# A change to a kernel

A Trainium2 kernel in raw Bass. Each change is traced through the code before it is run; then its result is given, and at the end why.

## The inputs

From the reference program:

~~~python
kernel_name = 'mk_xattn_ffn_d2_seqx_r8_4cc5ed'
~~~

The reference program's inputs, by name, type and shape:

~~~text
x: float32 [32, 128, 128]
ctx_1024: float32 [32, 128, 128]
mask_BxSxS2_ik1: int32 [32, 128, 128]
L0_xattn_Wq: float32 [128, 128]
L0_xattn_Wk: float32 [128, 128]
L0_xattn_Wv: float32 [128, 128]
L0_xattn_Wo: float32 [128, 128]
L0_ffn_W1: float32 [512, 128]
L0_ffn_b1: float32 [512]
L0_ffn_W2: float32 [128, 512]
L0_ffn_b2: float32 [128]
L1_xattn_Wq: float32 [128, 128]
L1_xattn_bq: float32 [128]
L1_xattn_Wk: float32 [32, 128]
L1_xattn_bk: float32 [32]
L1_xattn_Wv: float32 [32, 128]
L1_xattn_bv: float32 [32]
L1_xattn_Wo: float32 [128, 128]
L1_xattn_bo: float32 [128]
L1_xattn_ln_g: float32 [128]
L1_xattn_ln_b: float32 [128]
L1_ffn_wg_red: float32 [16, 128]
L1_ffn_wg: float32 [8, 16]
L1_ffn_w1: float32 [8, 128, 512]
L1_ffn_b1: float32 [8, 512]
L1_ffn_w2: float32 [8, 512, 128]
L1_ffn_b2: float32 [8, 128]
~~~

## The kernel

This version passes the check below. Parts that the changes do not touch are left out, as marked.

~~~python
# ... lines 1 to 4 stand in the diff
ALU = mybir.AluOpType
ACT = mybir.ActivationFunctionType
AX = mybir.AxisListType
F32 = mybir.dt.float32
BF16 = mybir.dt.bfloat16
F16 = mybir.dt.float16
I32 = mybir.dt.int32
B, S, D = 32, 128, 128
HEADS, DK = 16, 8
KV1 = 4
FF = 512
FC = FF // 128
EXPERTS, GATE = 8, 16
QUARTERS = 4
HQ = HEADS // QUARTERS
PAIR = 2 * S
PAIRS = B // 2
BODY = 6
AHEAD = 8
START = -4
# ... lines 25 to 39 left out
RW = 2 * D + 4
SCORE_AT, TOKEN_AT = 2 * D, 2 * D + 1
# ... lines 42 to 46 left out
BIG_ROUND = 12582912.0
def build(nc, a, out):
    ctx = ExitStack()
    with ctx:
        def sb(name, shape, dt=F32):
            return ctx.enter_context(nc.sbuf_tensor(name, shape, dt))
        sems = {}
        def sem(name):
            if name not in sems:
                sems[name] = ctx.enter_context(nc.semaphore(name))
            return sems[name]
        def count(value):
            return max(value, 0) if isinstance(value, int) else value
        SCORE = ctx.enter_context(nc.psum_tensor("score", [128, 2, 512], F32))
        SCORET = ctx.enter_context(nc.psum_tensor("scoreT", [128, 2, 512], F32))
        bank = [SCORE[:, 0, :], SCORE[:, 1, :], SCORET[:, 0, :], SCORET[:, 1, :]]
        bank += [ctx.enter_context(nc.psum_tensor(f"bank{i}", [128, 512], F32)) for i in range(4, 8)]
        PVOUT = bank[4]
        MAXT = bank[7][:, 256:320].bitcast(BF16)
        XNT, VAL = bank[5][:, 0:PAIR], bank[5][:, PAIR:2 * PAIR]
# ... lines 67 to 72 stand in the diff
        eyeb = sb("eyeb", [128, 128], BF16)
        ones = sb("ones", [128, 128])
        warm = sb("warm", [128, 1])
        negI = sb("negI", [128, 128], BF16)
        upper = sb("upper", [128, 128], BF16)
# ... lines 78 to 83 left out
        W1O = sb("W1O", [128, 128])
        W1G = sb("W1G", [128, 128])
        lnb = sb("lnb", [128, 128])
        cols = sb("cols", [128, 8])
        rowsb = sb("rowsb", [128, 3, 128])
        F1 = sb("F1", [128, FF])
# ... lines 90 to 93 left out
        wgr = sb("wgr", [EXPERTS, GATE])
        M1 = sb("M1", [128, EXPERTS, FF])
# ... lines 96 to 104 left out
        powers = sb("powers", [128, 9])
# ... lines 106 to 111 left out
        rest = [sb(f"rest{i}", [128, PAIR]) for i in range(2)]
# ... lines 113 to 134 left out
        qred = sb("qred", [128, 2])
        qgam = sb("qgam", [128, 2])
# ... lines 137 to 156 left out
        wgn = sb("wgn", [EXPERTS, 3])
        wgs = sb("wgs", [EXPERTS, 2, GATE])
# ... lines 159 to 174 left out
        nothing = blank[:, 0, 0:PAIR // 2].bitcast(BF16)
# ... lines 176 to 181 left out
        before = sb("before", [128, 128], BF16)
# ... lines 183 to 218 left out
        def body_loop(eng, step, first=-AHEAD, before=None):
            for t in range(first, BODY):
                run(step, t)
            with eng.Fori(1, NB) as i:
                body["i"] = i
                for j in range(BODY):
                    step(i * BODY + j, j)
            for t in range(NB * BODY, B + 3):
                if before and t in before:
                    before[t]()
                run(step, t)
        def every_pair(step):
            for p in range(PAIRS):
                step(p, p % 2)
        def pair_loop(eng, step):
            for p in range(2):
                step(p, p)
            with eng.Fori(1, (PAIRS - EARLY) // 2) as i:
                for b in range(2):
                    step(i * 2 + b, b)
            for p in range(PAIRS - EARLY, PAIRS):
                step(p, p % 2)
# ... lines 241 to 263 left out
        def _(sp):
            def load_x_chunk(c):
                w = B // X_CHUNKS
                sp.dma_start(X[:, c * w:(c + 1) * w, :], xd[:, c * w:(c + 1) * w, :]).then_inc(sem(f"x_loaded{c}"), 16)
# ... lines 268 to 330 left out
            body_loop(sp, step, START)
# ... lines 332 to 334 left out
            sp.dma_start(rows_d[0:DUMMIES * 128, 0:2 * D].rearrange("(n p) w -> p n w", p=128),
                         zero.unsqueeze(1).broadcast_to([128, DUMMIES, 2 * D])).then_inc(sem("rows_blank"), 16)
            sp.dma_start(rows_d[0:DUMMIES * 128, 2 * D:RW], a["tails"][0:DUMMIES * 128]).then_inc(sem("rows_blank"), 16)
            sp.dma_start(blank[:, :, 2 * D:RW], a["tails"][DUMMIES * 128:].rearrange("(e p) w -> p e w", p=128)
                         ).then_inc(sem("tails_loaded"), 16)
            body_loop(sp, attention(1))
# ... lines 341 to 347 left out
            def load_xn(j, r, row):
                sp.wait_ge(sem("b_transposed"), count(j - TURNS + 1))
                sp.dma_start(XA[r], rows_d[bass.ds(row, 128), 0:D]).then_inc(sem(f"xa_loaded{r}"), 16)
            def load_x(j, r, row):
                sp.wait_ge(sem("b_y_ready"), count(j - TURNS + 1))
                sp.wait_ge(sem("b_numbered"), count(j - TURNS + 1))
                sp.dma_start(XB[r], rows_d[bass.ds(row, 128), D:RW]).then_inc(sem(f"xb_loaded{r}"), 16)
# ... lines 355 to 366 left out
                if not isinstance(j, int) or 0 <= j + 1 < BLOCKS:
                    load_x(j + 1, (r + 1) % TURNS, rows[(r + 1) % TURNS])
            block_loop(sp, step, -TURNS, BLOCKS)
        @block.tensor
# ... lines 371 to 380 stand in the diff
                m = n_kv * DK
                NORM = (2, 4)[L]
                WQ, WK, WV, WO = ((W0[:, 0, :], W0[:, 2, :], W0[:, 4, :], W0[:, 5, :]) if L == 0 else
                                  (W1Q[:], W1K[:], W1V[:], W1O[:]))
# ... lines 385 to 435 left out
                def scores(t, half, k):
# ... lines 437 to 444 left out
                    pe.wait_ge(sem("maxima"), count(2 * (t + T0) + half))
# ... lines 446 to 456 left out
                def scoresT(t, half, k):
# ... lines 458 to 462 left out
                    pe.wait_ge(sem("exp_done"), count(2 * (t + T0) + half))
# ... lines 464 to 484 left out
                def pv(t, half, k):
# ... lines 486 to 490 left out
                    pe.wait_ge(sem("exp_done"), 2 * (t + T0) + half + 1)
# ... lines 492 to 510 left out
                def max_transpose(t):
                    pe.wait_ge(sem("attn_added"), count((t + T0) - 3))
# ... lines 513 to 552 left out
            def ffn(early):
                def transposes(p, b):
                    if is_pair(p):
                        pe.wait_ge(sem("f_xn_ready"), 2 * p + 2)
                        pe.wait_ge(sem("f_xnT_ready"), count(p - 1))
                        for h in range(2):
                            mm = nc.tensor.transpose(bank[b][:, h * S:(h + 1) * S], fxn[:, b, h, :], eye[:])
                        mm.then_inc(sem("f_transposed"), 1)
                def up(p, b):
                    if is_pair(p):
                        pe.wait_ge(sem("f_xnT_ready"), p + 1)
                        for c in range(FC):
                            if c % 2 == 0:
                                pe.wait_ge(sem("f_relu"), count(FC * (p - 1) + c + 2))
                            mm = nc.tensor.matmul(bank[2 + c // 2][:, c % 2 * PAIR:(c % 2 + 1) * PAIR], F1[:, c * 128:(c + 1) * 128],
                                                  fxnT[:, b, :], start=True, stop=True)
                            if c % 2 == 1:
                                mm.then_inc(sem("f_up"), 1)
                def down(p, b):
                    pe.wait_ge(sem("f_relu"), FC * (p + 1))
                    for h in range(2):
                        pe.wait_ge(sem("f_added"), count(2 * p + h - 1))
                        for c in range(FC):
                            mm = nc.tensor.matmul(bank[(4, 7)[h]][:, 0:128], hT[:, b, c, h * S:(h + 1) * S], F2[:, c, :],
                                                  start=(c == 0), stop=(c == FC - 1))
                        mm.then_inc(sem("f_down"), 1)
                def step(p, b):
                    transposes(p + 2, b)
# ... lines 581 to 594 stand in the diff
                    pe.wait_ge(sem("m_xn_dve"), 3 * (g + 1))
                    pe.wait_ge(sem("m_xn_act"), g + 1)
                    pe.wait_ge(sem("m_xT_ready"), count(g - 1))
                    for h in range(4):
                        mm = nc.tensor.transpose(bank[g % 2][:, h * S:(h + 1) * S], XR[:, 4 * g + h, 0:D], eye[:])
                    mm.then_inc(sem("m_transposed"), 1)
                def reduced(g):
                    pe.wait_ge(sem("m_xT_ready"), g + 1)
                    pe.wait_ge(sem("m_reduced_read"), count(g - 1))
                    nc.tensor.matmul(bank[2 + g % 2][0:GATE, :], WG[:], mxT[g % 2], start=True, stop=True
                                     ).then_inc(sem("m_reduced"), 1)
                def logits(g):
                    pe.wait_ge(sem("m_reduced_read"), g + 1)
                    pe.wait_ge(sem("logits_centred"), count(g - 1))
                    for h in range(4):
                        mm = nc.tensor.matmul(bank[4 + g % 2][:, h * EXPERTS:(h + 1) * EXPERTS],
                                              xrT[g % 2][:, h * S:(h + 1) * S], wgT[:], start=True, stop=True)
                    mm.then_inc(sem("m_logits"), 1)
                def ranks(g):
                    pe.wait_ge(sem("chosen_ready"), g + 1)
                    pe.wait_ge(sem("ranks_read"), count(g - 1))
                    o = bank[6 + g % 2][:, 0:4 * EXPERTS]
# ... lines 617 to 639 left out
                nc.tensor.matmul(bank[6][:, 0:EXPERTS], onesb[:], sums[:, G - 1, :], start=True, stop=True).then_inc(sem("counted"), 1)
            def experts():
                def step(j, r, turn):
                    n1, n2 = (r + 1) % TURNS, (r + 2) % TURNS
                    if not isinstance(j, int) or j + 2 < BLOCKS:
                        pe.wait_ge(sem(f"xa_loaded{n2}"), 16 * (turn + (r + 2) // TURNS))
                        pe.wait_ge(sem("b_xT_ready"), count(j + 2))
                        nc.tensor.transpose(bank[0][:, 0:128], XA[n2], eye[:]).then_inc(sem("b_transposed"), 1)
                    if not isinstance(j, int) or 0 <= j + 1 < BLOCKS:
# ... lines 649 to 651 left out
                        for c in range(FC):
                            mm = nc.tensor.matmul(bank[1 + n1][:, c * 128:(c + 1) * 128], W1e[n1][:, c * 128:(c + 1) * 128], bxT[n1],
                                                  start=True, stop=True)
                        mm.then_inc(sem("b_up"), 1)
                    if not isinstance(j, int) or 0 <= j < BLOCKS:
                        e = pe.value_load(expert[0:1, bass.ds(j, 1)], min_val=0, max_val=EXPERTS - 1)
                        pe.wait_ge(sem("b_y_ready"), count(j + 1 - TURNS))
                        nc.tensor.matmul(bank[4 + r][:, 0:D], thrice[:], bpieces[:, bass.ds(e, 1), :].rearrange("p o n -> p (o n)"),
                                         start=True, stop=False)
                        pe.wait_ge(sem("b_gelu"), count(j + 1))
                        for c in range(FC):
                            mm = nc.tensor.matmul(bank[4 + r][:, 0:D], bhT[r][:, c * 128:(c + 1) * 128],
                                                  M2[:, bass.ds(e, 1), c:c + 1, :].rearrange("p o c n -> p (o c n)"),
                                                  start=False, stop=(c == FC - 1))
                        mm.then_inc(sem("b_down"), 1)
                pe.wait_ge(sem("biases_cut"), 1)
                block_loop(pe, step, -2, BLOCKS)
            step = attention(0)
# ... lines 670 to 683 stand in the diff
            body_loop(pe, early, EARLY - AHEAD)
            gate()
            experts()
        @block.scalar
        def _(act):
            act.wait_ge(sem("ones_set"), 1)
            nc.scalar.activation(warm[:], ones[:, 0:1], ACT.Exp).then_inc(sem("warm"), 1)
            def attention(L):
                T0, P0 = L * B, L * PAIRS
                def evac_xnT(k):
                    p = pair(k)
                    if is_pair(p):
                        act.wait_ge(sem("xn_transposed"), p + P0 + 1)
                        act.wait_ge(sem("q_projected"), count(p + P0))
                        nc.scalar.copy(xnT[:], XNT).then_inc(sem("xnT_ready"), 1)
# ... lines 699 to 725 left out
                def exps(t, half):
                    if is_batch(t):
                        act.wait_ge(sem("scoresT_ready"), 2 * (t + T0) + half + 1)
                        act.wait_ge(sem("pv_done"), count(2 * (t + T0) + half - 1))
                        nc.scalar.activation(P32[:, half * 2:half * 2 + 2, :], SCORET[:], ACT.Exp, scale=SCALE).then_inc(sem("exp_done"), 1)
# ... lines 731 to 747 left out
                def normalise(k):
                    p = pair(k)
                    if is_pair(p):
                        if L == 0:
                            group = next(g for g, (_, end) in enumerate(GROUPS) if 2 * p < end) if isinstance(p, int) else len(GROUPS) - 1
                            act.wait_ge(sem("shifted0"), 2 * group + 2)
                        else:
                            act.wait_ge(sem("shifted1"), p + 1)
                        act.wait_ge(sem("xn_transposed"), count(p + P0))
                        for i in range(2):
                            x = X[:, 2 * p + i, :] if isinstance(p, int) else X[:, bass.ds(p * 2 + i, 1), :].rearrange("p o d -> p (o d)")
                            at = slice(2 * p + i, 2 * p + i + 1) if isinstance(p, int) else bass.ds(p * 2 + i, 1)
                            nc.scalar.activation(xn[:, i, :], x, ACT.Identity, bias=xsh[:, at], scale=xrs[:, at]
                                                 ).then_inc(sem("xn_ready"), 1)
                def step(t, j):
# ... lines 763 to 778 left out
                    if j % 2 == 0:
                        normalise(j + 8)
                    else:
                        evac_xnT(j + 7)
                return step
            def ffn(early):
                def evac_xnT(p, b):
                    if is_pair(p):
                        act.wait_ge(sem("f_transposed"), p + 1)
                        act.wait_ge(sem("f_up"), count(2 * (p - 1)))
                        nc.scalar.copy(fxnT[:, b, :], bank[b][:, 0:PAIR]).then_inc(sem("f_xnT_ready"), 1)
                def relus(p, b):
                    if is_pair(p):
                        for c in range(FC):
                            act.wait_ge(sem("f_up"), 2 * p + c // 2 + 1)
                            act.wait_ge(sem("f_down"), count(2 * (p - 1)))
                            nc.scalar.activation(hT[:, b, c, :], bank[2 + c // 2][:, c % 2 * PAIR:(c % 2 + 1) * PAIR], ACT.Relu,
                                                 bias=F1b[:, c:c + 1]).then_inc(sem("f_relu"), 1)
                def step(p, b):
# ... lines 798 to 807 stand in the diff
                    t = 4 * g + 3
                    nc.scalar.activation(XR[:, t, 0:D], X[:, t, :], ACT.Identity, bias=mshift[:, t:t + 1], scale=mrstd[:, t:t + 1]
                                         ).then_inc(sem("m_xn_act"), 1)
                act.wait_ge(sem("m_shifted"), 1)
                normalise(0)
                for g in range(G + 4):
# ... lines 814 to 817 left out
                    if g + 1 < G:
                        normalise(g + 1)
                    if g < G:
                        act.wait_ge(sem("m_transposed"), g + 1)
                        act.wait_ge(sem("m_reduced"), count(g - 1))
                        nc.scalar.copy(mxT[g % 2], bank[g % 2][:]).then_inc(sem("m_xT_ready"), 1)
                    if 1 <= g <= G:
                        act.wait_ge(sem("m_reduced"), g)
                        act.wait_ge(sem("m_logits"), count(g - 2))
                        nc.scalar.copy(xrT[(g - 1) % 2][:], bank[2 + (g - 1) % 2][0:GATE, :]).then_inc(sem("m_reduced_read"), 1)
            def experts():
                def step(j, r, turn):
                    n1, n2 = (r + 1) % TURNS, (r + 2) % TURNS
                    if not isinstance(j, int) or j + 2 < BLOCKS:
                        act.wait_ge(sem("b_transposed"), count(j + 3))
                        nc.scalar.copy(bxT[n2], bank[0][:, 0:128]).then_inc(sem("b_xT_ready"), 1)
                    if not isinstance(j, int) or 0 <= j + 1 < BLOCKS:
                        act.wait_ge(sem("b_up"), count(j + 2))
                        for c in range(FC):
                            ins = nc.scalar.activation(bhT[n1][:, c * 128:(c + 1) * 128], bank[1 + n1][:, c * 128:(c + 1) * 128],
                                                       ACT.Gelu, bias=b1e[n1][:, c:c + 1])
                        ins.then_inc(sem("b_gelu"), 1)
                nc.scalar.activation(warm[:], ones[:, 0:1], ACT.Gelu).then_inc(sem("warm"), 1)
                block_loop(act, step, -2, BLOCKS)
            step = attention(0)
# ... lines 843 to 851 stand in the diff
        @block.gpsimd
        def _(pool):
            nc.gpsimd.memset(powers[:, 0:4], -0.5).then_inc(sem("powers_set"), 1)
            nc.gpsimd.memset(powers[:, 4:5], 0.5).then_inc(sem("powers_set"), 1)
            nc.gpsimd.memset(powers[:, 5:9], LN_EPS).then_inc(sem("powers_set"), 1)
# ... lines 857 to 862 left out
            def rstd_of(name, index, n, mv_, rs_, depth=1):
                pool.wait_ge(sem(name + "_stats"), count(2 * n * (index + 1)))
                pool.wait_ge(sem(name), count(n * (index + 1 - depth)))
                nc.gpsimd.tensor_tensor(rs_, mv_[:, :, 1:2].rearrange("p n o -> p (n o)"), powers[:, 5:5 + n], ALU.add).then_inc(sem(name + "_rstd"), 1)
                pool.wait_ge(sem(name + "_rstd"), 2 * index + 1)
                nc.gpsimd.tensor_tensor(rs_, rs_, powers[:, 0:n], ALU.pow).then_inc(sem(name + "_rstd"), 1)
            def x_shift(name, tiles, n, index):
                nc.gpsimd.tensor_tensor(xrs[:, tiles], xmv[:, tiles, 1], powers[:, 5:6].broadcast_to([128, n]), ALU.add
                                        ).then_inc(sem(name + "_rstd"), 1)
                pool.wait_ge(sem(name + "_rstd"), 3 * index + 1)
                nc.gpsimd.tensor_tensor(xrs[:, tiles], xrs[:, tiles], powers[:, 0:1].broadcast_to([128, n]), ALU.pow
                                        ).then_inc(sem(name + "_rstd"), 1)
                pool.wait_ge(sem(name + "_rstd"), 3 * index + 2)
                nc.gpsimd.tensor_tensor(xsh[:, tiles], xmv[:, tiles, 0], xrs[:, tiles], ALU.mult).then_inc(sem(name + "_rstd"), 1)
                pool.wait_ge(sem(name + "_rstd"), 3 * index + 3)
                nc.gpsimd.tensor_tensor(xsh[:, tiles], zero[:, 0:n], xsh[:, tiles], ALU.subtract).then_inc(sem(name), 2)
# ... lines 879 to 882 left out
            def attention(L):
                T0, P0 = L * B, L * PAIRS
                def whole(k, which):
                    p = pair(k)
                    if is_pair(p):
# ... lines 888 to 890 left out
                        nc.gpsimd.tensor_tensor(full[which][:], rotA[which][:], rotB[which][:], ALU.add).then_inc(sem(f"{nm}_full"), 1)
                def cut(k, which):
                    p = pair(k)
                    if is_pair(p):
                        nm = "qk"[which]
                        m = 128 if L == 0 or which == 0 else KV1 * DK
                        h, f, r, pc = (piece[which][0:m, 0, :], full[which][0:m, :], rest[which][0:m, :], piece[which])
                        pool.wait_ge(sem(f"{nm}_high"), p + P0 + 1)
                        nc.gpsimd.tensor_tensor(pc[0:m, 1, :], f, h, ALU.subtract).then_inc(sem(f"{nm}_pieces"), 1)
                        nc.gpsimd.tensor_tensor(r, f, h, ALU.subtract).then_inc(sem(f"{nm}_pieces"), 1)
                        pool.wait_ge(sem(f"{nm}_pieces"), 3 * (p + P0) + 2)
                        nc.gpsimd.tensor_tensor(pc[0:m, 2, :], r, pc[0:m, 1, :], ALU.subtract).then_inc(sem(f"{nm}_pieces"), 1)
                def split_max(t, k):
                    if is_batch(t):
                        nm = negmax[:, k % 2]
                        pool.wait_ge(sem("maxima"), 2 * (t + T0) + 2)
                        pool.wait_ge(sem("negmax_transposed"), count(t + T0))
                        nc.gpsimd.tensor_tensor(negp[:, :, 0, :], nm, zero[:, 0:HEADS].rearrange("p (r h) -> p r h", r=2), ALU.add).then_inc(sem("negmax_split"), 1)
                        pool.wait_ge(sem("negmax_split"), 4 * (t + T0) + 1)
                        nc.gpsimd.tensor_tensor(negrest[:], nm, negp[:, :, 0, :], ALU.subtract).then_inc(sem("negmax_split"), 1)
                        nc.gpsimd.tensor_tensor(negp[:, :, 1, :], nm, negp[:, :, 0, :], ALU.subtract).then_inc(sem("negmax_split"), 1)
                        pool.wait_ge(sem("negmax_split"), 4 * (t + T0) + 3)
                        nc.gpsimd.tensor_tensor(negp[:, :, 2, :], negrest[:], negp[:, :, 1, :], ALU.subtract).then_inc(sem("negmax_split"), 1)
                def out_rstd(t, k):
                    if is_batch(t):
                        o = orstd[:, k % BODY:k % BODY + 1]
                        pool.wait_ge(sem("out_norm1"), 4 * t + 4)
                        pool.wait_ge(sem("attn_added"), count(t + B + 1 - BODY))
                        nc.gpsimd.tensor_tensor(o, omv[:, k % BODY, 1:2], powers[:, 5:6], ALU.add).then_inc(sem("out_rstd"), 1)
                        pool.wait_ge(sem("out_rstd"), 2 * t + 1)
                        nc.gpsimd.tensor_tensor(o, o, powers[:, 0:1], ALU.pow).then_inc(sem("out_rstd"), 1)
                def add_bias(k):
                    p = pair(k)
                    if is_pair(p):
                        pool.wait_ge(sem("xn_ready"), 2 * (p + P0) + 2)
                        x = X[:, 2 * p:2 * p + 2, :] if isinstance(p, int) else X[:, bass.ds(p * 2, 2), :]
                        nc.gpsimd.tensor_tensor(x, x, rowsb[:, 1:2, :].broadcast_to([128, 2, 128]), ALU.add).then_inc(sem("x_biased"), 1)
# ... lines 928 to 944 left out
                nc.gpsimd.memset(Qs[i][:], 0.0).then_inc(sem("stacks_cleared"), 1)
            for t in range(-AHEAD, START):
                if t > -AHEAD:
                    x_group(t + AHEAD)
# ... lines 949 to 957 stand in the diff
                    rstd_of("f_xn_ready", p, 2, fmv[:, b], frstd[:, b], 2)
            def ffn_bias(p):
                if is_pair(p):
                    pool.wait_ge(sem("f_xn_ready"), 2 * p + 2)
                    x = X[:, 2 * p:2 * p + 2, :] if isinstance(p, int) else X[:, bass.ds(p * 2, 2), :]
                    nc.gpsimd.tensor_tensor(x, x, rowsb[:, 2:3, :].broadcast_to([128, 2, 128]), ALU.add).then_inc(sem("f_biased"), 1)
            def ffn_step(p, b):
                ffn_rstd(p + 4, b)
                ffn_bias(p + 2)
                if b == 1:
# ... lines 968 to 977 stand in the diff
            body_loop(pool, early, EARLY - AHEAD)
            pool.wait_ge(sem("m_stats"), 2 * B)
            nc.gpsimd.tensor_tensor(mrstd[:], mmv[:, :, 1], powers[:, 5:6].broadcast_to([128, B]), ALU.add).then_inc(sem("m_rstd"), 1)
            pool.wait_ge(sem("m_rstd"), 1)
            nc.gpsimd.tensor_tensor(mrstd[:], mrstd[:], powers[:, 0:1].broadcast_to([128, B]), ALU.pow).then_inc(sem("m_rstd"), 1)
# ... lines 983 to 989 left out
            def step(j, r, turn):
# ... lines 991 to 993 left out
                nc.gpsimd.tensor_copy(by[r].bitcast(I32)[:, D:D + 1], XB[r].bitcast(I32)[:, TOKEN_AT - D:TOKEN_AT - D + 1]
# ... lines 995 to 998 left out
                at_ = by[r].bitcast(I32)[:, D:D + 1]
                nc.gpsimd.indirect_dma_start(out=out, out_offset=bass.IndirectOffsetOnAxis(ap=at_, axis=0),
                                             in_=by[r][:, 0:D], in_offset=None).then_inc(sem(f"gone_out{r}"), 16)
# ... lines 1002 to 1005 left out
        def _(dve):
            nc.vector.memset(ones[:], 1.0).then_inc(sem("ones_set"), 1)
            nc.vector.memset(XR[:, :, SCORE_AT:RW], 0.0).then_inc(sem("tails_cleared"), 1)
            nc.vector.memset(onesb[:], 1.0).then_inc(sem("ones_set"), 1)
            nc.vector.memset(first[:], 0.0).then_inc(sem("ones_set"), 1)
            nc.vector.memset(negp[:], 0.0).then_inc(sem("ones_set"), 1)
            heads = Vc[:].rearrange("p b (h e) -> p (b h) e", e=VCOL)
            nc.vector.memset(heads[:, :, DK + 1:VCOL], 0.0).then_inc(sem("ones_set"), 1)
            nc.vector.memset(heads[:, :, DK], 1.0).then_inc(sem("ones_set"), 1)
            dve.wait_ge(sem("ones_set"), 6)
            nc.vector.memset(first[0:1, 2, EXPERTS:EXPERTS + 1], -128.0 * B).then_inc(sem("ones_set"), 1)
            dve.wait_ge(sem("ones_set"), 7)
# ... lines 1018 to 1029 left out
            def attention(L):
# ... lines 1031 to 1050 left out
                def values(k):
                    p, j = pair(k), k % BODY
                    if is_pair(p):
# ... lines 1054 to 1059 left out
                        nc.vector.tensor_tensor(v, src, bias, ALU.add).then_inc(sem("v_ready"), 1)
# ... lines 1061 to 1070 left out
                def maxima(t, half, k):
                    if is_batch(t):
                        dve.wait_ge(sem("scores_ready"), 2 * (t + T0) + half + 1)
                        dve.wait_ge(sem("negmax_split"), count(4 * (t + T0) - 4))
                        nc.vector.tensor_reduce(negmax[:, k % 2, :, half * HQ:(half + 1) * HQ],
                                                SCORE[:].rearrange("p r (h k) -> p r h k", h=HQ),
                                                AX.X, ALU.max, negate=True).then_inc(sem("maxima"), 1)
                headed = HEADED.rearrange("p (h e) -> p h e", e=HALF)
                def denominators(t):
                    if is_batch(t):
                        dve.wait_ge(sem("headed"), t + T0 + 1)
                        nc.vector.reciprocal(rden[:], headed[:, :, DK:VW].rearrange("p h o -> p (h o)")).then_inc(sem(f"out_norm{L}"), 1)
                def norm_out(t):
                    if is_batch(t):
                        dve.wait_ge(sem("out_transposed"), count(t + T0))
                        dve.wait_ge(sem(f"out_norm{L}"), NORM * t + 1)
                        nc.vector.tensor_tensor(onorm[:].rearrange("p (h d) -> p h d", d=DK), headed[:, :, 0:DK],
                                                rden[:].unsqueeze(2).broadcast_to([128, HEADS, DK]), ALU.mult).then_inc(sem(f"out_norm{L}"), 1)
# ... lines 1089 to 1098 left out
                def add_out(t, k):
                    if is_batch(t):
# ... lines 1101 to 1104 left out
                        if L == 0:
                            nc.vector.tensor_tensor(x, x, OUTP, ALU.add).then_inc(sem("attn_added"), 1)
                        else:
                            dve.wait_ge(sem("out_rstd"), 2 * t + 2)
                            nc.vector.scalar_tensor_tensor(x, OUTP, orstd[:, k % BODY:k % BODY + 1], x, ALU.mult, ALU.add
                                                           ).then_inc(sem("attn_added"), 1)
                def tile_stats(t):
                    if is_batch(t):
                        dve.wait_ge(sem("attn_added"), t + T0 + 1)
# ... lines 1114 to 1116 left out
                def step(t, j):
                    add_out(t - 3, j - 3)
                    maxima(t + 2, 0, j + 2)
# ... lines 1120 to 1131 left out
                    maxima(t + 2, 1, j + 2)
# ... lines 1133 to 1135 left out
            def ffn(early):
                def x_of(p):
                    if isinstance(p, int):
                        return lambda i: X[:, 2 * p + i, :]
                    return lambda i: X[:, bass.ds(p * 2 + i, 1), :].rearrange("p o d -> p (o d)")
                def stats_of(p, b):
                    if is_pair(p):
                        norm_stats("f_xn_ready", p, 2, x_of(p), fstats[:, b], fmv[:, b])
                def normalise(p, b):
                    if is_pair(p):
                        dve.wait_ge(sem("f_transposed"), count(p - 1))
                        norm_apply("f_xn_ready", p, 2, x_of(p), fmv[:, b], frstd[:, b], lambda i: fxn[:, b, i, :])
                def add(p):
                    dve.wait_ge(sem("f_biased"), p + 1)
                    for h in range(2):
                        dve.wait_ge(sem("f_down"), 2 * p + h + 1)
                        x = x_of(p)(h)
                        nc.vector.tensor_tensor(x, x, bank[(4, 7)[h]][:, 0:128], ALU.add).then_inc(sem("f_added"), 1)
                def x_stats(p):
                    dve.wait_ge(sem("f_added"), 2 * p + 2)
                    for t in range(2 * p, 2 * p + 2):
                        nc.vector.bn_stats(xst[:, t, :], X[:, t, :]).then_inc(sem("x1_stats"), 1)
                    dve.wait_ge(sem("x1_stats"), 4 * p + 2)
                    for t in range(2 * p, 2 * p + 2):
                        nc.vector.bn_aggr(xmv[:, t, :], xst[:, t, :]).then_inc(sem("x1_stats"), 1)
                def step(p, b):
                    stats_of(p + 4, b)
                    normalise(p + 3, 1 - b)
# ... lines 1164 to 1176 stand in the diff
                dve.wait_ge(sem("m_stats"), B)
                for t in range(B):
                    nc.vector.bn_aggr(mmv[:, t, :], mstats[:, t, :]).then_inc(sem("m_stats"), 1)
                dve.wait_ge(sem("m_stats"), 2 * B)
                dve.wait_ge(sem("m_rstd"), 2)
                nc.vector.scalar_tensor_tensor(mshift[:], mmv[:, :, 0], -1.0, mrstd[:], ALU.mult, ALU.mult).then_inc(sem("m_shifted"), 1)
                per = [128, 4, EXPERTS]
                ranks = rank[:].unsqueeze(1).broadcast_to(per)
                def choose(g):
                    tiles = slice(4 * g, 4 * g + 4)
                    src = bank[4 + g % 2][:, 0:4 * EXPERTS].rearrange("p (h e) -> p h e", h=4)
                    dve.wait_ge(sem("m_logits"), g + 1)
                    nc.vector.tensor_reduce(top[:, 0, tiles], src, AX.X, ALU.max, negate=True).then_inc(sem("topped"), 1)
                    dve.wait_ge(sem("topped"), 3 * g + 1)
                    nc.vector.tensor_tensor(lg[:, tiles, :], src, top[:, 0, tiles].unsqueeze(2).broadcast_to(per), ALU.add
                                            ).then_inc(sem("logits_centred"), 1)
                    dve.wait_ge(sem("logits_centred"), g + 1)
                    nc.vector.scalar_tensor_tensor(cand[:, tiles, :], lg[:, tiles, :], 0.0, ranks, ALU.is_ge, ALU.mult).then_inc(sem("topped"), 1)
                    dve.wait_ge(sem("topped"), 3 * g + 2)
                    nc.vector.tensor_reduce(top[:, 1, tiles], cand[:, tiles, :], AX.X, ALU.max).then_inc(sem("topped"), 1)
# ... lines 1197 to 1200 left out
                    with nc.allow_low_precision("counts up to B are exact"):
                        nc.vector.tensor_reduce(sums[:, g, :], chosen[:, 0:4 * g + 4, :].rearrange("p t e -> p e t"), AX.X, ALU.add
                                                ).then_inc(sem("summed"), 1)
                def place_of(g):
                    tiles = slice(4 * g, 4 * g + 4)
                    dve.wait_ge(sem("gate_exp"), g + 1)
                    nc.vector.tensor_reduce(top[:, 2, tiles], ex[:, tiles, :], AX.X, ALU.add).then_inc(sem("gate_summed"), 1)
                    dve.wait_ge(sem("ranked"), g + 1)
                    nc.vector.tensor_tensor(product[:, tiles, :], bank[6 + g % 2][:, 0:4 * EXPERTS].rearrange("p (t e) -> p t e", e=EXPERTS),
                                            chosen[:, tiles, :], ALU.mult).then_inc(sem("ranks_read"), 1)
                    dve.wait_ge(sem("gate_summed"), g + 1)
                    dve.wait_ge(sem("tokens_numbered"), 1)
                    nc.vector.reciprocal(XR[:, tiles, SCORE_AT], top[:, 2, tiles]).then_inc(sem("scored"), 1)
                    dve.wait_ge(sem("ranks_read"), g + 1)
                    nc.vector.tensor_reduce(order[:, tiles], product[:, tiles, :], AX.X, ALU.add).then_inc(sem("ordered"), 1)
                    dve.wait_ge(sem("ordered"), g + 1)
                    nc.vector.scalar_tensor_tensor(sloti[:, tiles], top[:, 1, tiles], float(REGION), order[:, tiles], ALU.mult, ALU.add
                                                   ).then_inc(sem("slots_ready"), 1)
                for g in range(G + 4):
                    if g < G:
                        for t in range(4 * g, 4 * g + 3):
                            nc.vector.tensor_scalar(XR[:, t, 0:D], X[:, t, :], mmv[:, t, 0:1], mrstd[:, t:t + 1], ALU.subtract, ALU.mult
# ... lines 1223 to 1230 left out
                nc.vector.tensor_scalar(n, c, 63.5, 1.0 / 128, ALU.add, ALU.mult).then_inc(sem("placing"), 1)
                nc.vector.scalar_tensor_tensor(ends[:], rank[0:1, :], float(REGION), c[0:1, :], ALU.mult, ALU.add).then_inc(sem("ends_ready"), 1)
                dve.wait_ge(sem("placing"), 1)
                nc.vector.tensor_scalar(n, n, BIG_ROUND, None, ALU.add).then_inc(sem("placing"), 1)
                dve.wait_ge(sem("placing"), 2)
                nc.vector.tensor_scalar(n, n, BIG_ROUND, None, ALU.subtract).then_inc(sem("placing"), 1)
                dve.wait_ge(sem("placing"), 3)
                nc.vector.tensor_tensor_scan(first[:, 0, 1:EXPERTS + 1], n, zero[:, 0:EXPERTS], 0.0, ALU.add, ALU.add).then_inc(sem("placing"), 1)
# ... lines 1239 to 1242 left out
                nc.vector.scalar_tensor_tensor(first[0:1, 2, 0:EXPERTS], rank[0:1, :], float(REGION), zero[0:1, 0:EXPERTS],
                                               ALU.mult, ALU.add).then_inc(sem("placing"), 1)
                dve.wait_ge(sem("placing"), 6)
                nc.vector.scalar_tensor_tensor(first[0:1, 2, 0:EXPERTS], first[0:1, 0, 0:EXPERTS], -128.0, first[0:1, 2, 0:EXPERTS],
                                               ALU.mult, ALU.add).then_inc(sem("placing"), 1)
                nc.vector.tensor_reduce(place[:, 0, :], past[:, 0], AX.X, ALU.add).then_inc(sem("placing"), 1)
                dve.wait_ge(sem("placing"), 8)
                nc.vector.tensor_scalar(expert[:], place[:, 0, :], float(EXPERTS - 1), None, ALU.min).then_inc(sem("placing"), 1)
                nc.vector.tensor_tensor(steps[:], first[0:1, 2, 1:EXPERTS + 1], first[0:1, 2, 0:EXPERTS], ALU.subtract).then_inc(sem("placing"), 1)
                dve.wait_ge(sem("placing"), 10)
                nc.vector.tensor_tensor(past[:, 1], past[:, 0], steps[:].unsqueeze(1).broadcast_to(over), ALU.mult).then_inc(sem("placing"), 1)
                dve.wait_ge(sem("placing"), 11)
                nc.vector.tensor_reduce(place[:, 1, :], past[:, 1], AX.X, ALU.add).then_inc(sem("placing"), 1)
                dve.wait_ge(sem("placing"), 12)
                nc.vector.scalar_tensor_tensor(place[:, 2, :], blk[:], 128.0, place[:, 1, :], ALU.mult, ALU.add).then_inc(sem("placing"), 1)
                dve.wait_ge(sem("placing"), 13)
                nc.vector.tensor_scalar(base[:], place[:, 2, :], float(EXPERTS * REGION), None, ALU.add).then_inc(sem("expert_ready"), 1)
            def experts():
                def step(j, r, turn):
# ... lines 1262 to 1266 left out
                    if not isinstance(j, int) or 0 <= j < BLOCKS:
# ... lines 1268 to 1270 left out
                        nc.vector.scalar_tensor_tensor(by[r][:, 0:D], bank[4 + r][:, 0:D], XB[r][:, SCORE_AT - D:SCORE_AT - D + 1],
                                                       XB[r][:, 0:D], ALU.mult, ALU.add).then_inc(sem("b_y_ready"), 1)
# ... lines 1273 to 1279 left out
                nc.vector.tensor_tensor(brest[:], M2b[:], bpieces[:], ALU.subtract).then_inc(sem("bias_cut"), 1)
# ... lines 1281 to 1284 left out
                nc.vector.tensor_tensor(brest[64:96], brest[64:96], bpieces[64:96], ALU.subtract).then_inc(sem("bias_cut"), 1)
# ... lines 1286 to 1288 left out
            def x_group(g):
                lo, end = GROUPS[g]
                dve.wait_ge(sem(f"x_loaded{lo // (B // X_CHUNKS)}"), 16)
                for t in range(lo, end):
                    nc.vector.bn_stats(xst[:, t, :], X[:, t, :]).then_inc(sem("x0_stats"), 1)
# ... lines 1294 to 1301 left out
            for t in range(-AHEAD, START):
# ... lines 1303 to 1305 left out
            for g in range(START + AHEAD, len(GROUPS)):
                x_group(g)
            dve.wait_ge(sem("zeros_set"), 1)
            FW = (F1[:], F2[:].rearrange("p c n -> p (c n)"))
            def sum_weights():
# ... lines 1311 to 1351 stand in the diff
            gate()
            experts()
def rope_tables():
    inv = (1.0 / np.power(np.float32(10000.0), np.arange(0, DK, 2, dtype=np.float32) / np.float32(DK))).astype(np.float32)
# ... lines 1356 to 1373 left out
def kernel(**inputs):
    import ml_dtypes
    import concourse.bacc as bacc
    from concourse.bass_utils import run_bass_kernel_spmd
# ... lines 1378 to 1389 left out
    arrays = {
        "x": g["x"], "ctxT": g["ctx_1024"].reshape(B * S, D).T, "mask": g["mask_BxSxS2_ik1"],
# ... lines 1392 to 1395 left out
        "upper": np.triu(np.ones((128, 128)), 1).astype(ml_dtypes.bfloat16),
        "W1Q": g["L1_xattn_Wq"][order].T, "W1K": g["L1_xattn_Wk"][order1].T, "W1V": g["L1_xattn_Wv"].T, "W1O": g["L1_xattn_Wo"].T[packed],
# ... lines 1398 to 1419 left out
~~~

## The check

Each version is built for the chip and then run in the instruction-level simulator with its race detector on. The run must end, and the outputs must be finite and agree with the reference within bounds. A version can fail by a data race, a semaphore race, a deadlock, NaN or inf, wrong values, a read of memory that it has not written, or a refusal by the build. The simulator fills memory that was never written with NaN and refuses most reads of bytes that still belong to an earlier tile.

## Change 1, to the kernel above

~~~diff
--- before.py
+++ after.py
@@ -1,4 +1,5 @@
 from contextlib import ExitStack
+from functools import partial
 import numpy as np
 import concourse.bass as bass
 from concourse import mybir
@@ -67,6 +68,7 @@
         HEADED = bank[5][:, 0:HEADS * HALF]
         QK = bank[6]
         OUTT, OUTP = bank[7][:, 0:128], bank[7][:, 128:256]
+        SUMS, FOLD = bank[7][:, 320:322], bank[7][:, 384:512]
         XR = sb("XR", [128, B, RW])
         X = XR[:, :, D:2 * D]
         eye = sb("eye", [128, 128])
@@ -371,10 +373,8 @@
         def _(pe):
             pe.wait_ge(sem("first_loaded"), FIRST_LOADED)
             def quantize_sums():
-                pe.wait_ge(sem("maxima"), 2 * B)
-                for i in range(2):
-                    pe.wait_ge(sem("abs_summed"), count(i + 1))
-                    nc.tensor.matmul(bank[i][:, 0:1], ones[:], qred[:, i:i + 1], start=True, stop=True).then_inc(sem("abs_total"), 1)
+                pe.wait_ge(sem("abs_summed"), 2)
+                nc.tensor.matmul(SUMS, ones[:], qred[:], start=True, stop=True).then_inc(sem("abs_total"), 1)
             def attention(L):
                 T0, P0 = L * B, L * PAIRS
                 n_kv = (HEADS, KV1)[L]
@@ -581,14 +581,20 @@
                     up(p + 1, 1 - b)
                     down(p, b)
                     run_early(early, p)
-                pe.wait_ge(sem("attn_added"), B)
-                transposes(0, 0)
-                transposes(1, 1)
-                pe.wait_ge(sem("quantized"), 2)
-                pe.wait_ge(sem("ln_folded"), 2)
-                up(0, 0)
-                pair_loop(pe, step)
-                pe.wait_ge(sem("f_added"), 2 * PAIRS)
+                def first_transposes():
+                    pe.wait_ge(sem("maxima"), 2 * B)
+                    transposes(0, 0)
+                    transposes(1, 1)
+                def first_up():
+                    pe.wait_ge(sem("exp_done"), 2 * B)
+                    pe.wait_ge(sem("quantized"), 2)
+                    up(0, 0)
+                def rest():
+                    pe.wait_ge(sem("ln_folded"), 2)
+                    pe.wait_ge(sem("attn_added"), B)
+                    pair_loop(pe, step)
+                    pe.wait_ge(sem("f_added"), 2 * PAIRS)
+                return first_transposes, first_up, rest
             def gate():
                 G = B // 4
                 def transposes(g):
@@ -670,14 +676,16 @@
             for t in range(-AHEAD, START):
                 run(step, t)
             pe.wait_ge(sem("weights_loaded"), LOADED)
-            def fold_norm():
+            def bias_through():
                 pe.wait_ge(sem("ln_scaled"), 2)
-                pe.wait_ge(sem("exp_done"), 2 * B)
-                nc.tensor.matmul(bank[2][:, 0:128], ones[:], W1G[:], start=True, stop=True).then_inc(sem("ln_summed"), 1)
-                nc.tensor.matmul(bank[3][:, 0:128], lnb[:], W1O[:], start=True, stop=True).then_inc(sem("ln_summed"), 1)
-            body_loop(pe, step, START, {B: quantize_sums, B + 1: fold_norm})
+                nc.tensor.matmul(FOLD, lnb[:], W1O[:], start=True, stop=True).then_inc(sem("ln_summed"), 1)
+            def column_sums():
+                nc.tensor.matmul(FOLD, ones[:], W1G[:], start=True, stop=True).then_inc(sem("ln_summed"), 1)
             early = attention(1)
-            ffn(early)
+            first_transposes, first_up, rest = ffn(early)
+            body_loop(pe, step, START, {B - 7: quantize_sums, B - 3: bias_through, B - 2: column_sums,
+                                        B: first_transposes, B + 1: first_up})
+            rest()
             pe.wait_ge(sem("gate_unit"), 5)
             nc.tensor.transpose(bank[2][0:GATE, 0:EXPERTS], wgs[:, 1, :], eye[0:EXPERTS, 0:EXPERTS]).then_inc(sem("gate_T"), 1)
             pe.wait_ge(sem("gate_unitT"), 1)
@@ -798,10 +806,13 @@
                     evac_xnT(p + 2, b)
                     relus(p + 1, 1 - b)
                     run_early(early, p)
-                evac_xnT(0, 0)
-                evac_xnT(1, 1)
-                relus(0, 0)
-                pair_loop(act, step)
+                def first_evacs():
+                    evac_xnT(0, 0)
+                    evac_xnT(1, 1)
+                def rest():
+                    relus(0, 0)
+                    pair_loop(act, step)
+                return first_evacs, rest
             def gate():
                 G = B // 4
                 def normalise(g):
@@ -843,9 +854,10 @@
             for t in range(-AHEAD, START):
                 run(step, t)
             act.wait_ge(sem("weights_loaded"), LOADED)
-            body_loop(act, step, START)
             early = attention(1)
-            ffn(early)
+            first_evacs, rest = ffn(early)
+            body_loop(act, step, START, {B + 1: first_evacs})
+            rest()
             body_loop(act, early, EARLY - AHEAD)
             gate()
             experts()
@@ -949,9 +961,6 @@
                 run(step, t)
             for g in range(START + AHEAD, len(GROUPS)):
                 x_group(g)
-            body_loop(pool, step, START)
-            pool.wait_ge(sem("gate_unit"), 2)
-            nc.gpsimd.tensor_tensor(wgn[:, 1:2], wgn[:, 0:1], powers[0:EXPERTS, 4:5], ALU.pow).then_inc(sem("gate_norm"), 1)
             early = attention(1)
             def ffn_rstd(p, b):
                 if is_pair(p):
@@ -968,10 +977,14 @@
                     pool.wait_ge(sem("x1_stats"), 4 * p + 4)
                     x_shift("shifted1", slice(2 * p - 2, 2 * p + 2), 4, p // 2)
                 run_early(early, p)
+            def gate_norm():
+                ffn_rstd(3, 1)
+                pool.wait_ge(sem("gate_unit"), 2)
+                nc.gpsimd.tensor_tensor(wgn[:, 1:2], wgn[:, 0:1], powers[0:EXPERTS, 4:5], ALU.pow).then_inc(sem("gate_norm"), 1)
+            body_loop(pool, step, START, {B - 2: partial(ffn_rstd, 0, 0), B - 1: partial(ffn_rstd, 1, 1),
+                                          B: partial(ffn_rstd, 2, 0), B + 1: gate_norm})
             pool.wait_ge(sem("weights_loaded"), LOADED)
             pool.wait_ge(sem("ln_folded"), 2)
-            for p in range(4):
-                ffn_rstd(p, p % 2)
             ffn_bias(0)
             ffn_bias(1)
             every_pair(ffn_step)
@@ -1164,13 +1177,16 @@
                     add(p)
                     x_stats(p)
                     run_early(early, p)
-                dve.wait_ge(sem("attn_added"), B)
-                stats_of(0, 0)
-                for p in range(3):
-                    stats_of(p + 1, (p + 1) % 2)
-                    normalise(p, p % 2)
-                every_pair(step)
-                dve.wait_ge(sem("f_added"), 2 * PAIRS)
+                def begin(p):
+                    dve.wait_ge(sem("attn_added"), 2 * p + 2)
+                    stats_of(p, p % 2)
+                    if p:
+                        normalise(p - 1, (p - 1) % 2)
+                def rest():
+                    dve.wait_ge(sem("attn_added"), B)
+                    every_pair(step)
+                    dve.wait_ge(sem("f_added"), 2 * PAIRS)
+                return begin, rest
             def gate():
                 G = B // 4
                 dve.wait_ge(sem("attn_added"), 2 * B)
@@ -1311,41 +1327,48 @@
                 dve.wait_ge(sem("weights_loaded"), LOADED)
                 for i, w in enumerate(FW):
                     nc.vector.tensor_reduce(qred[:, i:i + 1], w, AX.X, ALU.add, apply_absolute_value=True).then_inc(sem("abs_summed"), 1)
-            def quantize():
-                for i, w in enumerate(FW):
-                    dve.wait_ge(sem("abs_total"), i + 1)
-                    nc.vector.tensor_scalar(qgam[:, i:i + 1], bank[i][:, 0:1], 1.0 / (FF * D), 1e-5, ALU.mult, ALU.add).then_inc(sem(f"quant{i}"), 1)
-                    dve.wait_ge(sem(f"quant{i}"), 1)
-                    nc.vector.reciprocal(qred[:, i:i + 1], qgam[:, i:i + 1]).then_inc(sem(f"quant{i}"), 1)
-                    dve.wait_ge(sem(f"quant{i}"), 2)
-                    nc.vector.tensor_scalar(w, w, qred[:, i:i + 1], 1.0, ALU.mult, ALU.min).then_inc(sem(f"quant{i}"), 1)
-                    dve.wait_ge(sem(f"quant{i}"), 3)
-                    nc.vector.tensor_scalar(w, w, -1.0, BIG_ROUND, ALU.max, ALU.add).then_inc(sem(f"quant{i}"), 1)
-                    dve.wait_ge(sem(f"quant{i}"), 4)
-                    nc.vector.tensor_scalar(w, w, BIG_ROUND, None, ALU.subtract).then_inc(sem("quantized"), 1)
+            def mean_abs():
+                dve.wait_ge(sem("abs_total"), 1)
+                nc.vector.tensor_scalar(qgam[:], SUMS, 1.0 / (FF * D), 1e-5, ALU.mult, ALU.add).then_inc(sem("mean_abs"), 1)
+                dve.wait_ge(sem("mean_abs"), 1)
+                nc.vector.reciprocal(qred[:], qgam[:]).then_inc(sem("mean_abs"), 1)
+            def quantize(i):
+                w = FW[i]
+                dve.wait_ge(sem("mean_abs"), 2)
+                nc.vector.tensor_scalar(w, w, qred[:, i:i + 1], 1.0, ALU.mult, ALU.min).then_inc(sem(f"quant{i}"), 1)
+                dve.wait_ge(sem(f"quant{i}"), 1)
+                nc.vector.tensor_scalar(w, w, -1.0, BIG_ROUND, ALU.max, ALU.add).then_inc(sem(f"quant{i}"), 1)
+                dve.wait_ge(sem(f"quant{i}"), 2)
+                nc.vector.tensor_scalar(w, w, BIG_ROUND, None, ALU.subtract).then_inc(sem("quantized"), 1)
             def scale_norm():
                 nc.vector.tensor_scalar(W1G[:], W1O[:], cols[:, 2:3], None, ALU.mult).then_inc(sem("ln_scaled"), 1)
                 nc.vector.tensor_scalar(lnb[:], ones[:], cols[:, 3:4], None, ALU.mult).then_inc(sem("ln_scaled"), 1)
+            def fold_bias():
+                dve.wait_ge(sem("ln_summed"), 1)
+                nc.vector.tensor_tensor(rowsb[:, 1, :], FOLD, rowsb[:, 1, :], ALU.add).then_inc(sem("ln_folded"), 1)
             def fold_norm():
+                begin(0)
                 dve.wait_ge(sem("ln_summed"), 2)
-                nc.vector.scalar_tensor_tensor(W1O[:], bank[2][:, 0:128], -1.0 / D, W1G[:], ALU.mult, ALU.add).then_inc(sem("ln_folded"), 1)
-                nc.vector.tensor_tensor(rowsb[:, 1, :], bank[3][:, 0:128], rowsb[:, 1, :], ALU.add).then_inc(sem("ln_folded"), 1)
-            def weights_ready():
-                sum_weights()
-                scale_norm()
-            body_loop(dve, step, START, {B - 1: weights_ready, B: quantize, B + 2: fold_norm})
-            nc.vector.tensor_tensor(wgs[:, 0, :], wgr[:], wgr[:], ALU.mult).then_inc(sem("gate_unit"), 1)
-            dve.wait_ge(sem("gate_unit"), 1)
-            nc.vector.tensor_reduce(wgn[:, 0:1], wgs[:, 0, :], AX.X, ALU.add).then_inc(sem("gate_unit"), 1)
-            dve.wait_ge(sem("gate_unit"), 2)
-            dve.wait_ge(sem("gate_norm"), 1)
-            nc.vector.tensor_scalar(wgn[:, 2:3], wgn[:, 1:2], 1e-4, None, ALU.max).then_inc(sem("gate_unit"), 1)
-            dve.wait_ge(sem("gate_unit"), 3)
-            nc.vector.reciprocal(wgn[:, 0:1], wgn[:, 2:3]).then_inc(sem("gate_unit"), 1)
-            dve.wait_ge(sem("gate_unit"), 4)
-            nc.vector.tensor_scalar(wgs[:, 1, :], wgr[:], wgn[:, 0:1], None, ALU.mult).then_inc(sem("gate_unit"), 1)
+                nc.vector.scalar_tensor_tensor(W1O[:], FOLD, -1.0 / D, W1G[:], ALU.mult, ALU.add).then_inc(sem("ln_folded"), 1)
+            def gate_square():
+                begin(3)
+                nc.vector.tensor_tensor(wgs[:, 0, :], wgr[:], wgr[:], ALU.mult).then_inc(sem("gate_unit"), 1)
+                dve.wait_ge(sem("gate_unit"), 1)
+                nc.vector.tensor_reduce(wgn[:, 0:1], wgs[:, 0, :], AX.X, ALU.add).then_inc(sem("gate_unit"), 1)
+            def gate_unit():
+                dve.wait_ge(sem("gate_unit"), 2)
+                dve.wait_ge(sem("gate_norm"), 1)
+                nc.vector.tensor_scalar(wgn[:, 2:3], wgn[:, 1:2], 1e-4, None, ALU.max).then_inc(sem("gate_unit"), 1)
+                dve.wait_ge(sem("gate_unit"), 3)
+                nc.vector.reciprocal(wgn[:, 0:1], wgn[:, 2:3]).then_inc(sem("gate_unit"), 1)
+                dve.wait_ge(sem("gate_unit"), 4)
+                nc.vector.tensor_scalar(wgs[:, 1, :], wgr[:], wgn[:, 0:1], None, ALU.mult).then_inc(sem("gate_unit"), 1)
             early = attention(1)
-            ffn(early)
+            begin, rest = ffn(early)
+            body_loop(dve, step, START, {B - 8: sum_weights, B - 7: mean_abs, B - 6: partial(quantize, 0), B - 5: partial(quantize, 1),
+                                         B - 4: scale_norm, B - 3: fold_bias, B - 2: fold_norm, B - 1: partial(begin, 1),
+                                         B: partial(begin, 2), B + 1: gate_square, B + 2: gate_unit})
+            rest()
             dve.wait_ge(sem("gate_T"), 1)
             nc.vector.tensor_copy(wgT[:], bank[2][0:GATE, 0:EXPERTS]).then_inc(sem("gate_unitT"), 1)
             body_loop(dve, early, EARLY - AHEAD)
~~~

### Trace

1. Hunks in order.
- Import `partial`.
- New views `SUMS` = bank 7 columns 320:322 and `FOLD` = bank 7 columns 384:512.
- PE `quantize_sums`: one matmul into `SUMS`, waiting `abs_summed` 2.
- PE `ffn` split into `first_transposes` (banks 0, 1), `first_up` (banks 2, 3) and `rest`.
- PE `bias_through` and `column_sums`, both into `FOLD`; hooks at 25, 29, 30, 32, 33.
- ACT: `first_evacs` at 33, then `rest`.
- Pool: `ffn_rstd` 0..3 at 30, 31, 32, 33; `gate_norm` at 33.
- DVE: `begin(p)`, `mean_abs`, `quantize(i)`, `fold_bias`, `fold_norm`, `gate_square`, `gate_unit`; hooks at 24..34.

2. Are all hooks executed? `body_loop` calls `before[t]()` only for t in `range(NB * BODY, B + 3)`. NB is in left out lines. The Fori body calls steps with symbolic t, and `normalise(j + 8)` would run off the end unless t + 8 <= 31, so the loop must end by 24. NB = 4 gives t = 24..34. The first hook is B - 8 = 24 and the last B + 2 = 34, so every key falls inside.

3. Names. `rest` is also the SBUF list used by `cut` as `rest[which][0:m, :]`. An assignment `..., rest = ffn(early)` makes it local in the PE, ACT and DVE functions. `cut` belongs to Pool, whose function assigns no `rest`, so it still resolves to the list. `begin` is assigned before `body_loop` runs `fold_norm`. The name clash is harmless in the printed code.

4. Space in bank 7. `OUTT` 0:128, `OUTP` 128:256, `MAXT` 256:320, `SUMS` 320:322, `FOLD` 384:512: disjoint, inside 512 fp32. Each new matmul has start and stop, and is one instruction. The Trainium skill's PSUM page says a first matmul clears written bits of the whole bank but no data, so neighbours lose nothing unless a group is open; hooks run between steps on the in-order PE queue. `SUMS` is [128, 2] from `ones` [128, 128] and `qred` [128, 2]; column i is the total of column i of `qred`, as before.

5. Bank collision in bank 7 between PE and DVE. Could `SUMS` be written while DVE reads `OUTP`? DVE at 24: `sum_weights`, then step 24 with `add_out(21)`. DVE at 25: `mean_abs` waits `abs_total` 1, then `add_out(22)`. So `add_out(22)` follows the matmul. For `add_out(21)`, PE needs a wait in its step 24. `max_transpose(t)` waits `attn_added` >= t - 3. With index s + 1 in step s, `max_transpose(25)` waits 22, which is `add_out(21)` finished. The PE step body is left out, so the index is inferred: `maxima(s + 2)` is produced in DVE step s, and the wait t - 3 at t = s + 1 names exactly the tile DVE adds in step s. This inference supports the order; the printed lines do not prove it.

6. Same question for ACT evacuations of `OUTT` and `MAXT`. The existing PE writes to bank 7 already need those reads finished, and `scoresT` consumes the transposed maxima. Those waits are in left out lines; nothing printed contradicts them.

7. `column_sums` has no wait of its own. Does it overwrite `FOLD` while `fold_bias` reads it? PE at 29: `bias_through` gives `ln_summed` 1. DVE at 29: `fold_bias` reads, then `add_out(26)` makes `attn_added` 27. PE step 29 has `max_transpose(30)` waiting 30 - 3 = 27 under the same index. DVE executes in order, and `attn_added` 27 comes after `fold_bias`. PE then reaches hook 30. DVE at 30 waits `ln_summed` 2 before reading `FOLD` and before `add_out(27)`, keeping the bank clear. The paired hook numbers fit this chain.

8. Values through the fold. `bias_through` reads `W1O` before `fold_norm` overwrites it: `fold_norm` waits `ln_summed` 2. `column_sums` reads `W1G`, whose write PE saw through `ln_scaled` 2. `ln_folded` reaches 2; PE `rest` and Pool both wait for 2 before layer 1 work. `rowsb[:, 1, :]` is read by `add_bias`, which Pool runs for layer 1 after that wait.

9. Quantization counts. `abs_summed` 2 precedes `mean_abs`; `mean_abs` goes 1, 2, and `qred` is rewritten only after `abs_total` 1, so PE has read it. `quant{i}` goes 1, 2 with waits 1, 2. `quantized` gets 2 by hook 27, and `first_up` waits 2.

10. FFN prologue on DVE and Pool. `begin(0)` at 30 needs `attn_added` 2; 27 are done. Pool 30 takes rstd 0. `begin(1)` at 31: stats 1, normalise 0, `f_xn_ready` 2. `begin(2)` at 32: stats 2, normalise 1, `f_xn_ready` 4. `begin(3)` at 33: stats 3, normalise 2, waiting `f_transposed` 1 from PE hook 32. This is the old order stats0, stats1, norm0, stats2, norm1, stats3, norm2, so two-deep `fmv` and `frstd` are reused as before. Pool rstd 2 waits `f_xn_ready` 2, rstd 3 waits 4; both arrive earlier.

11. Deadlock over hooks 32 and 33. PE 32 waits `maxima` 64 (DVE step 29) and `f_xn_ready` 2, 4 (DVE 31, 32). ACT 33 waits `f_transposed` 2 from PE 32; `f_up` counts are 0 or below. PE 33 waits `exp_done` 64, `quantized` 2, and `f_xnT_ready` 1 from ACT 33. DVE 33 waits PE 32. Pool 33 waits `gate_unit` 2 from DVE 33; DVE 34 waits `gate_norm` 1. Each wait points backwards, with no cycle.

12. Banks for the early FFN. Banks 0 and 1 are `SCORE`, read last by `maxima`, hence 64. Banks 2 and 3 are `SCORET`, read last by `exps`, hence `exp_done` 64. `down` uses banks 4 and 7 only inside `rest`, after `attn_added` B, which follows all `OUTP` reads and, in DVE order, the `FOLD` and `SUMS` reads. `ACT` relus stay in `rest`.

13. Gate counts: `gate_unit` goes 1, 2 in `gate_square` and 3, 4, 5 in `gate_unit`; PE still waits 5 before its transpose. `wgr` is covered by DVE's `weights_loaded` wait at hook 24.

14. Weighing. Nothing is certain to fail. The riskiest access is the unguarded `column_sums` write to `FOLD` in bank 7, closed by `attn_added` >= t - 3 in `max_transpose` if that runs for s + 1. Residual risk is a race in bank 7 from the hidden step order. The forecast is a pass.

Verdict before the run: it passes the check (chance of passing: 80 in 100).

### Result

The version passed the check. It also gave the right result on a Trainium2 chip.

## Why change 1 passed

A near version failed with a data race:

~~~text
PsumBankConflict: PSUM bank conflict (core 0): DVE READ(bank7) and the earlier PE WRITE(bank7) both use PSUM bank 7, partitions 0-31, and nothing orders them: the earlier instruction is PE instruction #1470 and engine DVE is only synchronized with PE instructions through #1469.
Prior Instruction I-2564 :  PE Matmult out=[dt.float32@bank7_set+321:[[512, 128], [1, 1]]] in=[dt.float32@qred_set+1:[[2, 128], [1, 1]], dt.float32@ones_set:[[128, 128], [1, 128]]] start_tensor_calc=True stop_tensor_calc=True tile_size=(128, 128) tile_position=(0, 0)  update:S[abs_total]++1
[cut]
~~~

From that version to this one (the hunks that bear on the fault; one other is left out):

~~~diff
--- before.py
+++ after.py
@@ -1330,17 +1329,15 @@
                     nc.vector.tensor_reduce(qred[:, i:i + 1], w, AX.X, ALU.add, apply_absolute_value=True).then_inc(sem("abs_summed"), 1)
             def mean_abs():
-                for i in range(2):
-                    dve.wait_ge(sem("abs_total"), i + 1)
-                    nc.vector.tensor_scalar(qgam[:, i:i + 1], SUMS[:, i:i + 1], 1.0 / (FF * D), 1e-5, ALU.mult, ALU.add).then_inc(sem(f"quant{i}"), 1)
-                for i in range(2):
-                    dve.wait_ge(sem(f"quant{i}"), 1)
-                    nc.vector.reciprocal(qred[:, i:i + 1], qgam[:, i:i + 1]).then_inc(sem(f"quant{i}"), 1)
+                dve.wait_ge(sem("abs_total"), 1)
+                nc.vector.tensor_scalar(qgam[:], SUMS, 1.0 / (FF * D), 1e-5, ALU.mult, ALU.add).then_inc(sem("mean_abs"), 1)
+                dve.wait_ge(sem("mean_abs"), 1)
+                nc.vector.reciprocal(qred[:], qgam[:]).then_inc(sem("mean_abs"), 1)
             def quantize(i):
                 w = FW[i]
+                dve.wait_ge(sem("mean_abs"), 2)
+                nc.vector.tensor_scalar(w, w, qred[:, i:i + 1], 1.0, ALU.mult, ALU.min).then_inc(sem(f"quant{i}"), 1)
+                dve.wait_ge(sem(f"quant{i}"), 1)
+                nc.vector.tensor_scalar(w, w, -1.0, BIG_ROUND, ALU.max, ALU.add).then_inc(sem(f"quant{i}"), 1)
                 dve.wait_ge(sem(f"quant{i}"), 2)
-                nc.vector.tensor_scalar(w, w, qred[:, i:i + 1], 1.0, ALU.mult, ALU.min).then_inc(sem(f"quant{i}"), 1)
-                dve.wait_ge(sem(f"quant{i}"), 3)
-                nc.vector.tensor_scalar(w, w, -1.0, BIG_ROUND, ALU.max, ALU.add).then_inc(sem(f"quant{i}"), 1)
-                dve.wait_ge(sem(f"quant{i}"), 4)
                 nc.vector.tensor_scalar(w, w, BIG_ROUND, None, ALU.subtract).then_inc(sem("quantized"), 1)
             def scale_norm():
~~~

The easiest place to break is the pair `quantize_sums` and `mean_abs`. In the old code the two totals went to `bank[0]` and `bank[1]`, so DVE could read the first after `abs_total` 1 while PE wrote the second elsewhere. The change puts both totals in `SUMS`, which is bank 7 columns 320:322.

The near version kept two matmuls and the per-column wait `dve.wait_ge(sem("abs_total"), i + 1)`. At i = 0 the wait is met by the first matmul. The message names PE Matmult #1470, writing column 321 from `qred` offset 1, which is the second one. DVE was synchronized only through #1469. The message names only a DVE read of bank 7; the likely one is `tensor_scalar` on `SUMS[:, 0:1]`. The columns differ but the bank is the same.

This version issues one matmul, `nc.tensor.matmul(SUMS, ones[:], qred[:], ...)`, with one increment. `dve.wait_ge(sem("abs_total"), 1)` therefore covers every PE write to `SUMS` before the read.

The deciding rule is in the Trainium skill's PSUM page and in the message: two engines on one bank and quadrant must be ordered, even at disjoint columns. That page describes a hardware error and wrong reads on trn2. The near version on a chip: not run.

The trace in hindsight. The forecast was right. Step 4 ("one instruction") and step 9 (`abs_total` 1) hold the facts that decide it, but neither joins them: one matmul makes a wait for 1 cover the whole bank 7 write before DVE reads `SUMS`. Step 9 used that wait only for the rewriting of `qred`, and step 14 named `column_sums` as the riskiest access instead. Steps 5 and 7 rest on left-out lines for when `max_transpose` runs, step 6 on left-out waits, and step 2 infers NB = 4. The pass shows that the checker found nothing unordered on `SUMS` or `FOLD`; it does not prove the guessed index.

To carry over. When results that had separate PSUM banks are moved into one bank, check that the reader's wait covers the last matmul into that bank, and not only the one that wrote the columns being read, unless the later matmul is itself held until the read is done.
